# A change to a kernel

A Trainium2 kernel in raw Bass. Each change is traced through the code before it is run; then its result is given, and at the end why.

## The inputs

From the reference program:

~~~python
kernel_name = 'mk_dlrm_tower_d1_rec_r8_03b613'
~~~

The reference program's inputs, by name, type and shape:

~~~text
r_dense_proj: float32 [2048, 128]
ids: int32 [2048, 26]
tbl_0: float32 [12500, 128]
tbl_1: float32 [12500, 128]
tbl_2: float32 [125000, 128]
tbl_3: float32 [1000, 128]
tbl_4: float32 [12500, 128]
tbl_5: float32 [12500, 128]
tbl_6: float32 [12500, 128]
tbl_7: float32 [1250, 128]
tbl_8: float32 [12500, 128]
tbl_9: float32 [1250, 128]
tbl_10: float32 [1250, 128]
tbl_11: float32 [12500, 128]
tbl_12: float32 [1000, 128]
tbl_13: float32 [1000, 128]
tbl_14: float32 [1000, 128]
tbl_15: float32 [1250, 128]
tbl_16: float32 [1000, 128]
tbl_17: float32 [1000, 128]
tbl_18: float32 [1000, 128]
tbl_19: float32 [1000, 128]
tbl_20: float32 [1000, 128]
tbl_21: float32 [1250, 128]
tbl_22: float32 [1250, 128]
tbl_23: float32 [1250, 128]
tbl_24: float32 [12500, 128]
tbl_25: float32 [1250, 128]
W_top1: float32 [607, 512]
b_top1: float32 [512]
W_top2: float32 [512, 256]
b_top2: float32 [256]
W_top3: float32 [256, 1]
~~~

## The kernel

This version passes the check below.

~~~python
import concourse.bass as bass
from concourse import mybir
from contextlib import ExitStack
P = 128
TABLE_ROWS = [12500, 12500, 125000, 1000, 12500, 12500, 12500, 1250, 12500, 1250, 1250, 12500, 1000,
              1000, 1000, 1250, 1000, 1000, 1000, 1000, 1000, 1250, 1250, 1250, 12500, 1250]
BATCH, D, H1, H2 = 2048, 128, 512, 256
FEATURES = len(TABLE_ROWS)
VECS = FEATURES + 1
TILES = BATCH // P
PAIRS = TILES // 2
COLS = 2 * P
HC1, HALVES = H1 // P, COLS // P
STEPS = [([4, 13, 14], 8), ([15, 17, 18], 8), ([19, 20, 21], 8), ([26], 10)]
SEL_P = 125
NSEL = sum(len(fs) for fs, _ in STEPS)
STEP_AT = [sum(len(fs) for fs, _ in STEPS[:q]) for q in range(len(STEPS))]
WIDEST = max(len(fs) for fs, _ in STEPS)
SPREAD_SLOTS = 2
HOT_SLOTS = 3
SELECTIONS = [(0, 0), (1, 0), (0, 1), (1, 1), (0, 2), (0, 3), (1, 2), (1, 3)]
STEP_ORDER = [0, 1, 3, 2]
SELECTIONS += [(i, q) for i in range(2, PAIRS) for q in STEP_ORDER]
PLACES = SPREAD_SLOTS + 3
PLACE_OF = [0, 1, 2, 3, 0, 4, 1, 0] + [(u + 1) % SPREAD_SLOTS for u in range(8, len(SELECTIONS))]
EARLY_IDS = 4
CHUNKS_BEFORE = [sum(STEPS[q][1] for _, q in SELECTIONS[:u]) for u in range(len(SELECTIONS) + 1)]
STAGES = 3
GROUPS = [[1, 2, 3, 5], [6, 7, 8, 9], [10, 11, 12, 16], [22, 23, 24, 25]]
NGROUPS = len(GROUPS)
NGATHER = sum(len(g) for g in GROUPS)
SLOT_OF_GROUP = [sum(len(g) for g in GROUPS[:k]) for k in range(NGROUPS)]
ORDER = [0] + [f for fs, _ in STEPS for f in fs] + [f for g in GROUPS for f in g]
assert sorted(ORDER) == list(range(VECS))
SEL_POS, GATHER_POS = 1, 1 + NSEL
N_PER = VECS - 1
RECTANGLES = [[(0, 8, 11, 27)],
              [(8, 17, 17, 27), (0, 4, 4, 11), (0, 3, 1, 4)],
              [(17, 22, 22, 27), (8, 12, 12, 17), (4, 8, 8, 11), (4, 7, 5, 8), (8, 11, 9, 12),
               (12, 16, 13, 17), (17, 21, 18, 22), (22, 26, 23, 27)]]
PLACED = []
CHUNK_SIZES = []
for _k, _rectangles in enumerate(RECTANGLES):
    _row = 0
    for _n0, _n1, _m0, _m1 in _rectangles:
        PLACED.append((_k, _row, (_n0, _n1, _m0, _m1)))
        _row += (_n1 - _n0) * (_m1 - _m0)
    CHUNK_SIZES.append(_row)
NPAIRCHUNKS = len(CHUNK_SIZES)
LAST_BY_SP, LAST_BY_POOL = (0, 1, 4, 5, 6, 7), (2, 3, 8, 9, 10, 11)
PACK = 16 * len(PLACED)
GRAM_ROWS = 16
PIECES, PIECE_ROWS = 8, 4
VEC_SLOTS = 4
UNIT_USES = HC1 + HALVES
LAST_USES = (PAIRS - 1) * UNIT_USES
AFTER_GROUPS = (LAST_USES - 3, LAST_USES - 1)
DENSE_SLOTS = 3
def pair_row(n, m):
    return D + n * N_PER - n * (n - 1) // 2 + (m - n - 1)
def weight_rows():
    for k, row, (n0, n1, m0, m1) in PLACED:
        for n in range(n0, n1):
            for m in range(max(m0, n + 1), m1):
                a, b = sorted((ORDER[n], ORDER[m]))
                yield k, row + (n - n0) * (m1 - m0) + (m - m0), pair_row(a, b)
def last_step_of(i):
    return max(u for u, (j, _) in enumerate(SELECTIONS) if j == i)
def place_before(u):
    return max((v for v in range(u) if PLACE_OF[v] == PLACE_OF[u]), default=None)
def use_of_place(u):
    return PLACE_OF[:u + 1].count(PLACE_OF[u])
def chunks_of(i, q):
    u = SELECTIONS.index((i, q))
    out = [("select", u, c) for c in range(STEPS[q][1])]
    more = [("spread", u + 2)] if EARLY_IDS <= u + 2 < len(SELECTIONS) else []
    at = 1 if u + 2 <= 6 else 6
    return out[:at] + more + out[at:] + [("evict", u, 0), ("evict", u, 1)]
def products_of(t, pieces):
    return [("products", t, piece) for piece in pieces]
def split_of(unit):
    return [("split", unit, k) for k in range(NPAIRCHUNKS)]
def clump(t, g):
    before, after = [], []
    i, second = divmod(t, 2)
    if second and i >= 2:
        before = {3: [("hidden1", i - 1, 0)]}.get(g, [])
        after = {0: [("hidden2", i - 2, 1)]}.get(g, [])
    if t == 4:
        before = {1: [("hidden1", 0, 0)], 2: [("hidden1", 0, 2)]}.get(g, [])
        after = {1: [("hidden1", 0, 1)], 2: [("hidden1", 0, 3)], 3: [("hidden2", 0, 0)]}.get(g, [])
    elif not second and i >= 2:
        before = {0: [("hidden1", i - 2, 1)], 1: [("hidden1", i - 2, 2)], 2: [("hidden1", i - 2, 3)]}.get(g, [])
        after = {3: [("hidden2", i - 2, 0)]}.get(g, [])
    if g == 0 and not second and i >= 2:
        before = [("copy", t - 2, 1)] + before
    mine = products_of(t - 1, (2 * g, 2 * g + 1)) if t else []
    if t and (g == 1 or g == 3 and (not second or t < 3)):
        mine.append(("copy", t - 1, g // 2))
    return before + [("group", t, g)] + mine + after
def plan():
    def weave(chunks, clumps):
        out, n = [], 0
        for step in chunks:
            out.append(step)
            if step[0] == "select":
                n += 1
                out += clumps.get(n, [])
        return out
    last = PAIRS - 1
    out = [("lead",)] + [(part, k) for k in range(3) for part in ("table_hi", "table_lo")]
    early = {at: [("table_hi", k)] for at, k in ((4, 3), (8, 4), (12, 5), (16, 6), (20, 7), (24, 8), (29, 9))}
    early.update({at: [("table_lo", k)] for at, k in ((6, 3), (10, 4), (14, 5), (18, 6), (22, 7), (27, 8), (33, 9))})
    for at, step in ((20, clump(0, 0)), (24, clump(0, 1)), (28, clump(0, 2)), (31, clump(0, 3))):
        early[at] = early.get(at, []) + step
    out += weave(chunks_of(0, 0) + chunks_of(1, 0) + chunks_of(0, 1) + chunks_of(1, 1) + chunks_of(0, 2) + chunks_of(0, 3),
                 early) + [("w1",)]
    out += weave(chunks_of(1, 2) + chunks_of(1, 3), {1: clump(1, 0), 4: clump(1, 1), 7: clump(1, 2), 18: clump(1, 3)})
    for i in range(2, PAIRS):
        t = 2 * i
        first = {4 * g + 4: clump(t - 1, g) for g in range(NGROUPS)}
        second = {at: clump(t, g) for g, at in enumerate((10, 13, 16, 18))}
        if i == 2:
            first = {2 * g + 2: clump(2, g) for g in range(NGROUPS)}
            first.update({2 * g + 10: clump(3, g) for g in range(NGROUPS)})
            for k, step in enumerate(split_of(0)):
                second[11 + k] = [step] + second.get(11 + k, [])
        else:
            for k, step in enumerate(split_of(i - 2)):
                first[13 + k] = [step]
        if i == last:
            second = {10: [("copy", t - 2, 1), ("group", t, 0)] + products_of(t - 1, (0, 1)) + [("hidden1", i - 2, 1)]
                      + products_of(t - 1, (2, 3)) + [("copy", t - 1, 0)],
                      13: [("group", t, 1)] + products_of(t - 1, (4, 5)) + [("hidden1", i - 2, 2)]
                      + products_of(t - 1, (6, 7)) + [("copy", t - 1, 1)],
                      16: [("hidden1", i - 2, 3), ("group", t, 2)],
                      18: [("group", t, 3), ("hidden2", i - 2, 0)]}
        out += weave(chunks_of(i, 0) + chunks_of(i, 1), first)
        out += weave(chunks_of(i, 3) + chunks_of(i, 2), second)
    t, unit = TILES - 1, last - 1
    out += [("group", t, 0)] + products_of(t - 1, (0, 1)) + [("hidden2", last - 2, 1)]
    out += products_of(t - 1, (2, 3)) + [("copy", t - 1, 0), ("dense", last, 0)]
    out += products_of(t - 1, (4, 5)) + [("group", t, 1)] + products_of(t - 1, (6, 7)) + [("copy", t - 1, 1)]
    out += split_of(unit) + [("group", t, 2), ("dense", last, 1), ("hidden1", unit, 0), ("group", t, 3)]
    out += [("hidden1", unit, 1)] + products_of(t, (0, 1)) + [("dense", last, 2)] + products_of(t, (2, 3))
    out += [("copy", t, 0), ("dense", last, 3)] + products_of(t, (4, 5)) + [("hidden1", unit, 2)]
    out += products_of(t, (6, 7)) + [("copy", t, 1), ("hidden1", unit, 3), ("last_split", 0)]
    out += [("hidden2", unit, 0), ("hidden2", unit, 1), ("last_split", 1)]
    out += [("last_hidden1", 0), ("last_split", 2), ("last_hidden1", 1), ("last_hidden1", 2)]
    return out + [("hidden2", last, s) for s in range(HALVES)]
PLAN = plan()
EVICTS = [step[1:] for step in PLAN if step[0] == "evict"]
def evicted(u, s):
    return EVICTS.index((u, s)) + 1
def use_of(unit, k):
    return unit * UNIT_USES + k
def dlrm_tower(nc, dense_t, ids_gather, ids_select, tables, w1_pairs, w1_dense_rows, w1_tail_rows, w2, small_cols, b2, w3, out):
    f32, f32r, i32 = mybir.dt.float32, mybir.dt.float32r, mybir.dt.int32
    ALU = mybir.AluOpType
    ACT = mybir.ActivationFunctionType
    ctx = ExitStack()
    with ctx:
        def sb(name, shape, dt=f32):
            return ctx.enter_context(nc.sbuf_tensor(name, shape, dt))
        def bank(name):
            return ctx.enter_context(nc.psum_tensor(name, [P, 512], f32))
        def sem(name):
            return ctx.enter_context(nc.semaphore(name))
        ident = sb("ident", [P, P])
        row8_i, row10_i = sb("row8_i", [P, 8], i32), sb("row10_i", [P, 10], i32)
        row8, row10 = sb("row8", [P, 8]), sb("row10", [P, 10])
        ids_all = sb("ids_all", [P, TILES, FEATURES], i32)
        spread = sb("spread", [P, SPREAD_SLOTS, WIDEST * COLS], i32)
        onehot = sb("onehot", [P, HOT_SLOTS, WIDEST * COLS], f32r)
        hi8, lo8 = sb("hi8", [P, 9, 8 * D], f32r), sb("lo8", [P, 9, 8 * D], f32r)
        hi10, lo10 = sb("hi10", [P, 10 * D], f32r), sb("lo10", [P, 10 * D], f32r)
        gathered = sb("gathered", [P, 2, NGATHER, D])
        dense = sb("dense", [P, DENSE_SLOTS, COLS])
        vecs = sb("vecs", [P, VEC_SLOTS, P, VECS])
        products_all = sb("products", [P, N_PER, P])
        packed = sb("packed", [P, NPAIRCHUNKS, COLS])
        packed_hi = sb("packed_hi", [P, NPAIRCHUNKS, COLS], f32r)
        packed_lo = sb("packed_lo", [P, NPAIRCHUNKS, COLS], f32r)
        w1_hi = sb("w1_hi", [P, NPAIRCHUNKS, H1], f32r)
        w1_lo = sb("w1_lo", [P, NPAIRCHUNKS, H1], f32r)
        w1_dense = sb("w1_dense", [P, H1])
        w2_sb = sb("w2_sb", [P, HC1, H2])
        small = sb("small", [P, HC1])
        hidden = sb("hidden", [P, HC1 + 2, COLS])
        b2_row, w3_row = hidden[:, HC1, :], hidden[:, HC1 + 1, :]
        y = sb("y", [P, TILES])
        stage = products_all[:, :, :].rearrange("p m b -> p (m b)")[:, 0:STAGES * 8 * D] \
            .rearrange("p (k d) -> p k d", k=STAGES)
        raw10 = hidden[:, :, :].rearrange("p c b -> p (c b)")[:, 0:10 * D]
        w1_raw = products_all[:, :, :].rearrange("p m b -> p (m b)")[:, 0:NPAIRCHUNKS * H1] \
            .rearrange("p (k n) -> p k n", n=H1)
        packed_last = vecs[:, (TILES - 3) % VEC_SLOTS, :, :].rearrange("p b n -> p (b n)")[:, 0:NPAIRCHUNKS * COLS] \
            .rearrange("p (k b) -> p k b", k=NPAIRCHUNKS)
        w1_tail = dense[:, DENSE_SLOTS - H1 // COLS:DENSE_SLOTS, :].rearrange("p c b -> p (c b)")
        bank_s = [bank(f"bank_s{k}") for k in range(4)]
        bank_m = bank("bank_m")
        bank_t = bank("bank_t")
        bank_g = [bank(f"bank_g{k}") for k in range(2)]
        s_ident0, s_ident, s_iota, s_rows = sem("s_ident0"), sem("s_ident"), sem("s_iota"), sem("s_rows")
        s_ids, s_small, s_w1d, s_w1p, s_w2 = sem("s_ids"), sem("s_small"), sem("s_w1d"), sem("s_w1p"), sem("s_w2")
        s_raw = [sem(f"s_raw{k}") for k in range(NSEL)]
        s_hi, s_lo = sem("s_hi"), sem("s_lo")
        s_w1_hi, s_w1_lo, s_w1sum = sem("s_w1_hi"), sem("s_w1_lo"), sem("s_w1sum")
        s_spread = [sem(f"s_spread{k}") for k in range(PLACES)]
        s_dense = [sem(f"s_dense{k}") for k in range(DENSE_SLOTS)]
        s_gath = [[sem(f"s_gath{s}_{g}") for g in range(NGROUPS)] for s in range(2)]
        s_onehot, s_sel, s_ev = sem("s_onehot"), sem("s_sel"), sem("s_ev")
        s_t, s_t_act = sem("s_t"), sem("s_t_act")
        s_g, s_g_act, s_g_dve = sem("s_g"), sem("s_g_act"), sem("s_g_dve")
        s_pack = [sem(f"s_pack{s}") for s in range(2)]
        s_last = [sem(f"s_last{k}") for k in range(NPAIRCHUNKS)]
        s_last_pool = [sem(f"s_last_pool{k}") for k in range(NPAIRCHUNKS)]
        s_packed_hi, s_packed_lo = sem("s_packed_hi"), sem("s_packed_lo")
        s_mlp, s_m_act, s_m_dve, s_biased = sem("s_mlp"), sem("s_m_act"), sem("s_m_dve"), sem("s_biased")
        s_rows2 = sem("s_rows2")
        s_out = sem("s_out")
        block = ctx.enter_context(nc.Block())
        def table_of(k):
            if k < 9:
                return hi8[:, k, :], lo8[:, k, :], stage[:, k % STAGES, :], 8
            return hi10[:, :], lo10[:, :], raw10, 10
        def selected_bank(u, j):
            return bank_s[2 * (u % 2) + j // 2], (j % 2) * COLS
        def mlp_bank(use):
            if use in AFTER_GROUPS:
                return bank_t
            return bank_m if use < LAST_USES else bank_s[(use - LAST_USES) % 4]
        def load_table(engine, k):
            f = [f for fs, _ in STEPS for f in fs][k]
            _, _, raw, chunks = table_of(k)
            src = tables[f - 1].rearrange("(p c) d -> p (c d)", c=chunks)
            lead = SEL_P // 16 * 16
            if STAGES <= k < 9:
                engine.wait_ge(s_lo, k - STAGES + 1)
            engine.dma_start(raw[0:lead, :], src[0:lead, :]).then_inc(s_raw[k], 16)
            engine.dma_start(raw[lead:SEL_P, :], src[lead:SEL_P, :]).then_inc(s_raw[k], 16)
        def products(t):
            return products_all[32 * (t % 2):32 * (t % 2) + N_PER, :, :]
        def pack_part(engine, t, n):
            k, row, (n0, n1, m0, m1) = PLACED[n]
            s = t % 2
            to = packed if t < TILES - 2 else packed_last
            return engine.dma_start(to[row:row + (n1 - n0) * (m1 - m0), k, s * P:(s + 1) * P],
                                    products(t)[n0:n1, m0 - 1:m1 - 1, :])
        def ids_of(u, partitions):
            n = len(STEPS[SELECTIONS[u][1]][0])
            place = PLACE_OF[u]
            if place < SPREAD_SLOTS:
                ids = spread[0:partitions, place, 0:n * COLS]
            elif place == SPREAD_SLOTS + 1:
                ids = packed[0:partitions, 0:n, :].rearrange("p n b -> p (n b)").bitcast(i32)
            else:
                first = 0 if place == SPREAD_SLOTS else HC1 - n
                ids = w2_sb[0:partitions, first:first + n, :].rearrange("p n b -> p (n b)").bitcast(i32)
            return ids.rearrange("p (n b) -> p n b", n=n)
        def load_spread(engine, u):
            i, q = SELECTIONS[u]
            n = len(STEPS[q][0])
            if place_before(u) is not None:
                engine.wait_ge(s_onehot, CHUNKS_BEFORE[place_before(u) + 1])
            engine.dma_start(ids_of(u, P), ids_select[i:i + 1, STEP_AT[q]:STEP_AT[q] + n, :].to_broadcast([P, n, COLS])) \
                .then_inc(s_spread[PLACE_OF[u]], 16)
        @block.sync
        def _(sp):
            def load_dense(i):
                if i >= DENSE_SLOTS:
                    sp.wait_ge(s_mlp, use_of(i - DENSE_SLOTS, HC1 - 1) + 1)
                sp.dma_start(dense[:, i % DENSE_SLOTS, :], dense_t[:, i * COLS:(i + 1) * COLS]) \
                    .then_inc(s_dense[i % DENSE_SLOTS], 16)
            def pack(t):
                sp.wait_ge(s_g_act, 2 * t + 2)
                sp.wait_ge(s_g_dve, 2 * t + 2)
                if t >= TILES - 2:
                    for n in LAST_BY_SP:
                        pack_part(sp, t, n).then_inc(s_last[PLACED[n][0]], 16)
                    return
                if t >= 2 and t % 2 == 0:
                    sp.wait_ge(s_packed_lo, t // 2 * NPAIRCHUNKS)
                for n in range(len(PLACED)):
                    pack_part(sp, t, n).then_inc(s_pack[t % 2], 16)
            sp.dma_start(ids_all[:, :, :], ids_gather).then_inc(s_ids, 16)
            load_spread(sp, 0)
            for k in range(3):
                load_table(sp, k)
            load_spread(sp, 1)
            load_dense(0)
            for k in range(3, 10):
                load_table(sp, k)
                if k in (5, 7):
                    load_spread(sp, 2 + (k - 5) // 2)
            sp.dma_start(w1_dense[:, :], w1_dense_rows).then_inc(s_w1d, 16)
            sp.dma_start(w1_tail, w1_tail_rows).then_inc(s_w1d, 16)
            sp.dma_start(small[:, :], small_cols).then_inc(s_small, 16)
            sp.wait_ge(s_lo, 9)
            sp.dma_start(w1_raw, w1_pairs).then_inc(s_w1p, 16)
            sp.wait_ge(s_onehot, CHUNKS_BEFORE[max(u for u in range(len(SELECTIONS)) if PLACE_OF[u] >= SPREAD_SLOTS) + 1])
            sp.dma_start(w2_sb[:, :, :], w2).then_inc(s_w2, 16)
            sp.wait_ge(s_w1sum, 1)
            load_dense(1)
            sp.dma_start(b2_row, b2.to_broadcast([P, H2])).then_inc(s_rows2, 16)
            sp.dma_start(w3_row, w3.to_broadcast([P, H2])).then_inc(s_rows2, 16)
            for t in range(TILES):
                pack(t)
                if t % 2 == 1 and t // 2 + 2 < PAIRS:
                    load_dense(t // 2 + 2)
            sp.wait_ge(s_m_dve, TILES)
            sp.dma_start(out.rearrange("(p t) o -> p (t o)", t=TILES), y[:, :]).then_inc(s_out, 16)
            sp.wait_ge(s_out, 16)
        @block.gpsimd
        def _(pool):
            pool.memset(ident[:, :], 0.0).then_inc(s_ident0, 1)
            pool.iota(row8_i[:, :], pattern=[[1, 8]], base=0, channel_multiplier=8).then_inc(s_iota, 1)
            pool.iota(row10_i[:, :], pattern=[[1, 10]], base=0, channel_multiplier=10).then_inc(s_iota, 1)
            pool.wait_ge(s_ident0, 1)
            pool.affine_select(out=ident[:, :], in_=ident[:, :], compare_op=ALU.not_equal, fill=1.0,
                               base=0, pattern=[[-1, P]], channel_multiplier=1).then_inc(s_ident, 1)
            pool.wait_ge(s_ids, 16)
            for t in range(TILES):
                for g, features in enumerate(GROUPS):
                    if t >= 2:
                        pool.wait_ge(s_t, (t - 2) * NGROUPS + g + 1)
                    for j, f in enumerate(features):
                        pool.indirect_dma_start(
                            out=gathered[:, t % 2, SLOT_OF_GROUP[g] + j, :], out_offset=None, in_=tables[f - 1][:, :],
                            in_offset=bass.IndirectOffsetOnAxis(ap=ids_all[:, t, f - 1:f], axis=0)) \
                            .then_inc(s_gath[t % 2][g], 16)
            for t in (TILES - 2, TILES - 1):
                pool.wait_ge(s_g_act, 2 * t + 2)
                pool.wait_ge(s_g_dve, 2 * t + 2)
                for n in LAST_BY_POOL:
                    pack_part(pool, t, n).then_inc(s_last_pool[PLACED[n][0]], 16)
        @block.tensor
        def _(pe):
            def select(u, c):
                i, q = SELECTIONS[u]
                features, chunks = STEPS[q]
                if c == 0:
                    if u >= 2:
                        pe.wait_ge(s_ev, evicted(u - 2, 1))
                number = CHUNKS_BEFORE[u] + c
                pe.wait_ge(s_onehot, number + 1)
                for j in range(len(features)):
                    hi, lo, _, _ = table_of(STEP_AT[q] + j)
                    if i == 0 and c == 0:
                        pe.wait_ge(s_lo, STEP_AT[q] + j + 1)
                    dst, at = selected_bank(u, j)
                    for part in (hi, lo):
                        last = nc.tensor.matmul(dst[:, at:at + COLS], part[0:SEL_P, c * D:(c + 1) * D],
                                                onehot[0:SEL_P, number % HOT_SLOTS, j * COLS:(j + 1) * COLS],
                                                start=part is hi and c == 0 and at == 0,
                                                stop=part is lo and c == chunks - 1, skip_group_check=True)
                last.then_inc(s_sel, 1)
            def group(t, g):
                u = t * NGROUPS + g
                if u == 0:
                    pe.wait_ge(s_ident, 1)
                if u >= 1:
                    pe.wait_ge(s_t_act, u)
                n = len(GROUPS[g])
                pe.wait_ge(s_gath[t % 2][g], 16 * n * (t // 2 + 1))
                for j in range(n):
                    last = nc.tensor.transpose(bank_t[:, j * P:(j + 1) * P],
                                               gathered[:, t % 2, SLOT_OF_GROUP[g] + j, :], ident[:, :])
                last.then_inc(s_t, 1)
            def multiply(t, piece):
                i, s = divmod(t, 2)
                h, rows = piece // 4, range(piece % 4 * PIECE_ROWS, (piece % 4 + 1) * PIECE_ROWS)
                if piece == 0:
                    pe.wait_ge(s_t_act, (t + 1) * NGROUPS)
                    pe.wait_ge(s_ev, evicted(last_step_of(i), s))
                if piece % 4 == 0 and t >= 1:
                    pe.wait_ge(s_g_act, 2 * t + h - 1)
                    pe.wait_ge(s_g_dve, 2 * t + h - 1)
                for r in rows:
                    for j in range(4):
                        b = h * 64 + j * GRAM_ROWS + r
                        last = nc.tensor.matmul(bank_g[h][32 * j:32 * j + N_PER, r * N_PER:(r + 1) * N_PER],
                                                vecs[:, t % VEC_SLOTS, b, 0:N_PER], vecs[:, t % VEC_SLOTS, b, 1:VECS],
                                                start=True, stop=True)
                if piece % 4 == 3:
                    last.then_inc(s_g, 1)
            def dense_part(unit, c):
                first = use_of(unit, c) >= LAST_USES
                return nc.tensor.matmul(mlp_bank(use_of(unit, c))[:, 0:COLS], w1_dense[:, c * P:(c + 1) * P],
                                        dense[:, unit % DENSE_SLOTS, :], start=first, stop=not first)
            def last_dense(unit, c):
                if c == 0:
                    pe.wait_ge(s_ev, len(EVICTS))
                dense_part(unit, c)
            def pair_products(dst, k, c, start, stop):
                rows = CHUNK_SIZES[k]
                for n, (w, x) in enumerate(((w1_hi, packed_hi), (w1_lo, packed_hi), (w1_hi, packed_lo))):
                    last = nc.tensor.matmul(dst[:, 0:COLS], w[0:rows, k, c * P:(c + 1) * P], x[0:rows, k, :],
                                            start=start and n == 0, stop=stop and n == 2)
                return last
            def hidden1_part(unit, c):
                use = use_of(unit, c)
                if c == 0:
                    if unit == 0:
                        pe.wait_ge(s_w1sum, 1)
                        pe.wait_ge(s_w1_lo, 1)
                if use in AFTER_GROUPS:
                    pe.wait_ge(s_t_act, TILES * NGROUPS)
                elif c > 0:
                    pe.wait_ge(s_m_act, unit * HC1 + c)
                elif unit > 0:
                    pe.wait_ge(s_m_dve, unit * HALVES)
                for k in range(NPAIRCHUNKS):
                    if c == 0:
                        pe.wait_ge(s_packed_lo, unit * NPAIRCHUNKS + k + 1)
                    pair_products(mlp_bank(use), k, c, k == 0, False)
                dense_part(unit, c).then_inc(s_mlp, 1)
            def last_hidden1(k):
                pe.wait_ge(s_packed_lo, (PAIRS - 1) * NPAIRCHUNKS + k + 1)
                for c in range(HC1):
                    last = pair_products(mlp_bank(use_of(PAIRS - 1, c)), k, c, False, k == NPAIRCHUNKS - 1)
                    if k == NPAIRCHUNKS - 1:
                        last.then_inc(s_mlp, 1)
            def hidden2_part(unit, half):
                use = use_of(unit, HC1 + half)
                if unit == 0 and half == 0:
                    pe.wait_ge(s_w2, 16)
                if half > 0 and unit < PAIRS - 2:
                    pe.wait_ge(s_m_dve, unit * HALVES + half)
                for k in range(HC1):
                    if half == 0:
                        ready = HC1 if unit < PAIRS - 2 else max(k + 1, HC1 - 1) if unit < PAIRS - 1 else k + 1
                        pe.wait_ge(s_m_act, unit * HC1 + ready)
                    last = nc.tensor.matmul(mlp_bank(use)[:, 0:H2], hidden[:, k, half * P:(half + 1) * P],
                                            w2_sb[:, k, :], start=k == 0, stop=k == HC1 - 1)
                last.then_inc(s_mlp, 1)
            for step in PLAN:
                if step[0] == "select":
                    select(*step[1:])
                elif step[0] == "group":
                    group(*step[1:])
                elif step[0] == "products":
                    multiply(*step[1:])
                elif step[0] == "dense":
                    last_dense(*step[1:])
                elif step[0] == "hidden1":
                    hidden1_part(*step[1:])
                elif step[0] == "last_hidden1":
                    last_hidden1(*step[1:])
                elif step[0] == "hidden2":
                    hidden2_part(*step[1:])
        @block.scalar
        def _(act):
            def store(dst, src):
                return nc.scalar.activation(dst, src, ACT.Copy)
            def split_table(k):
                hi, _, raw, _ = table_of(k)
                act.wait_ge(s_raw[k], 32)
                store(hi[0:SEL_P, :], raw[0:SEL_P, :]).then_inc(s_hi, 1)
            def evict(u, s):
                i, q = SELECTIONS[u]
                act.wait_ge(s_sel, CHUNKS_BEFORE[u + 1])
                t = 2 * i + s
                if t >= VEC_SLOTS:
                    act.wait_ge(s_g, 2 * (t - VEC_SLOTS) + 2)
                n = len(STEPS[q][0])
                pos = SEL_POS + STEP_AT[q]
                j = 0
                while j < n:
                    src, at = selected_bank(u, j)
                    run = min(n - j, 2 - at // COLS)
                    last = store(vecs[:, t % VEC_SLOTS, :, pos + j:pos + j + run].rearrange("p b n -> p n b"),
                                 src[:, at:at + run * COLS].rearrange("p (n b) -> p n b", n=run)[:, :, s * P:(s + 1) * P])
                    j += run
                last.then_inc(s_ev, 1)
            def store_group(t, g):
                i, s = divmod(t, 2)
                u = t * NGROUPS + g
                n, pos = len(GROUPS[g]), GATHER_POS + SLOT_OF_GROUP[g]
                act.wait_ge(s_t, u + 1)
                if g == 0:
                    if t >= VEC_SLOTS:
                        act.wait_ge(s_g, 2 * (t - VEC_SLOTS) + 2)
                    act.wait_ge(s_dense[i % DENSE_SLOTS], 16 * (i // DENSE_SLOTS + 1))
                    store(vecs[:, t % VEC_SLOTS, :, 0], dense[:, i % DENSE_SLOTS, s * P:(s + 1) * P])
                store(vecs[:, t % VEC_SLOTS, :, pos:pos + n].rearrange("p b n -> p n b"),
                      bank_t[:, 0:n * P].rearrange("p (n b) -> p n b", n=n)).then_inc(s_t_act, 1)
            def store_products(t, h):
                if h == 0:
                    if t > 1:
                        act.wait_ge(s_pack[t % 2], PACK * (t // 2))
                    elif t == 0:
                        act.wait_ge(s_w1_lo, 1)
                act.wait_ge(s_g, 2 * t + h + 1)
                for j in (0, 1):
                    b = h * 64 + j * GRAM_ROWS
                    last = store(products(t)[:, :, b:b + GRAM_ROWS],
                                 bank_g[h][32 * j:32 * j + N_PER, 0:GRAM_ROWS * N_PER]
                                 .rearrange("p (r m) -> p m r", r=GRAM_ROWS))
                last.then_inc(s_g_act, 1)
            def split(unit, k):
                if k == 0:
                    for s in range(2):
                        act.wait_ge(s_pack[s], PACK * (unit + 1))
                    if unit > 0:
                        act.wait_ge(s_mlp, use_of(unit - 1, HC1 - 1) + 1)
                rows = CHUNK_SIZES[k]
                store(packed_hi[0:rows, k, :], packed[0:rows, k, :]).then_inc(s_packed_hi, 1)
            def last_split(k):
                for who, done in ((LAST_BY_SP, s_last), (LAST_BY_POOL, s_last_pool)):
                    count = sum(PLACED[n][0] == k for n in who)
                    if count:
                        act.wait_ge(done[k], 2 * 16 * count)
                if k == 0:
                    act.wait_ge(s_mlp, use_of(PAIRS - 2, HC1 - 1) + 1)
                rows = CHUNK_SIZES[k]
                store(packed_hi[0:rows, k, :], packed_last[0:rows, k, :]).then_inc(s_packed_hi, 1)
            def relu(use, dst, col):
                act.wait_ge(s_mlp, use + 1)
                nc.scalar.activation(dst, mlp_bank(use)[:, 0:COLS], ACT.Relu, bias=small[:, col:col + 1]).then_inc(s_m_act, 1)
            def hidden_part(unit, k):
                if unit == 0 and k == 0:
                    act.wait_ge(s_small, 16)
                    act.wait_ge(s_lo, NSEL)
                relu(use_of(unit, k), hidden[:, k, :], k)
            for step in PLAN:
                if step[0] == "evict":
                    evict(*step[1:])
                elif step[0] == "group":
                    store_group(*step[1:])
                elif step[0] == "copy":
                    store_products(*step[1:])
                elif step[0] == "spread":
                    load_spread(act, *step[1:])
                elif step[0] == "table_hi":
                    split_table(*step[1:])
                elif step[0] == "w1":
                    act.wait_ge(s_w1p, 16)
                    store(w1_hi[:, :, :], w1_raw).then_inc(s_w1_hi, 1)
                elif step[0] == "split":
                    split(*step[1:])
                elif step[0] == "last_split":
                    last_split(*step[1:])
                elif step[0] == "hidden1":
                    hidden_part(*step[1:])
                elif step == ("last_hidden1", NPAIRCHUNKS - 1):
                    for k in range(HC1):
                        hidden_part(PAIRS - 1, k)
        @block.vector
        def _(dve):
            dve.wait_ge(s_iota, 2)
            nc.vector.tensor_copy(row8[:, :], row8_i[:, :])
            nc.vector.tensor_copy(row10[:, :], row10_i[:, :]).then_inc(s_rows, 1)
            dve.wait_ge(s_rows, 1)
            def split_table(k):
                hi, lo, raw, _ = table_of(k)
                dve.wait_ge(s_hi, k + 1)
                nc.vector.tensor_tensor(lo[0:SEL_P, :], raw[0:SEL_P, :], hi[0:SEL_P, :].bitcast(f32),
                                        ALU.subtract).then_inc(s_lo, 1)
            def build(number):
                if number >= CHUNKS_BEFORE[-1]:
                    return
                u = max(u for u in range(len(SELECTIONS)) if CHUNKS_BEFORE[u] <= number)
                c, chunks, n = number - CHUNKS_BEFORE[u], STEPS[SELECTIONS[u][1]][1], len(STEPS[SELECTIONS[u][1]][0])
                if c == 0:
                    dve.wait_ge(s_spread[PLACE_OF[u]], 16 * use_of_place(u))
                if number >= HOT_SLOTS:
                    dve.wait_ge(s_sel, number - HOT_SLOTS + 1)
                rows = row8 if chunks == 8 else row10
                nc.vector.tensor_scalar(
                    onehot[0:SEL_P, number % HOT_SLOTS, 0:n * COLS].rearrange("p (k b) -> p k b", k=n),
                    ids_of(u, SEL_P),
                    rows[0:SEL_P, c:c + 1], None, ALU.is_equal).then_inc(s_onehot, 1)
            def store_products(t, h):
                if h == 0 and t > 1:
                    dve.wait_ge(s_pack[t % 2], PACK * (t // 2))
                dve.wait_ge(s_g, 2 * t + h + 1)
                for j in (2, 3):
                    b = h * 64 + j * GRAM_ROWS
                    last = nc.vector.tensor_copy(products(t)[:, :, b:b + GRAM_ROWS],
                                                 bank_g[h][32 * j:32 * j + N_PER, 0:GRAM_ROWS * N_PER]
                                                 .rearrange("p (r m) -> p m r", r=GRAM_ROWS))
                last.then_inc(s_g_dve, 1)
            def split(unit, k):
                dve.wait_ge(s_packed_hi, unit * NPAIRCHUNKS + k + 1)
                rows = CHUNK_SIZES[k]
                nc.vector.tensor_tensor(packed_lo[0:rows, k, :], packed[0:rows, k, :],
                                        packed_hi[0:rows, k, :].bitcast(f32), ALU.subtract).then_inc(s_packed_lo, 1)
            def last_split(k):
                rows = CHUNK_SIZES[k]
                dve.wait_ge(s_packed_hi, (PAIRS - 1) * NPAIRCHUNKS + k + 1)
                nc.vector.tensor_tensor(packed_lo[0:rows, k, :], packed_last[0:rows, k, :],
                                        packed_hi[0:rows, k, :].bitcast(f32), ALU.subtract).then_inc(s_packed_lo, 1)
            def split_weights():
                dve.wait_ge(s_w1d, 32)
                nc.vector.tensor_tensor(w1_dense[:, :], w1_dense[:, :], w1_tail, ALU.add).then_inc(s_w1sum, 1)
                dve.wait_ge(s_w1_hi, 1)
                nc.vector.tensor_tensor(w1_lo[:, :, :], w1_raw, w1_hi[:, :, :].bitcast(f32), ALU.subtract) \
                    .then_inc(s_w1_lo, 1)
            def output(unit, half):
                use, col = use_of(unit, HC1 + half), unit * HALVES + half
                if col == 0:
                    dve.wait_ge(s_rows2, 32)
                dve.wait_ge(s_mlp, use + 1)
                h = mlp_bank(use)[:, 0:H2]
                nc.vector.tensor_tensor(h, h, b2_row, ALU.add).then_inc(s_biased, 1)
                dve.wait_ge(s_biased, col + 1)
                nc.vector.scalar_tensor_tensor(h, h, 0.0, w3_row, ALU.max, ALU.mult, accum_out=y[:, col:col + 1]) \
                    .then_inc(s_m_dve, 1)
            for step in PLAN:
                if step[0] == "select":
                    u, c = step[1:]
                    build(CHUNKS_BEFORE[u] + c + HOT_SLOTS)
                elif step[0] == "table_lo":
                    split_table(*step[1:])
                elif step[0] == "lead":
                    for number in range(HOT_SLOTS):
                        build(number)
                elif step[0] == "w1":
                    split_weights()
                elif step[0] == "copy":
                    store_products(*step[1:])
                elif step[0] == "split":
                    split(*step[1:])
                elif step[0] == "last_split":
                    last_split(*step[1:])
                elif step[0] == "hidden2":
                    output(*step[1:])
def kernel(**inputs):
    import numpy as np
    from concourse import bacc
    from concourse.bass_utils import run_bass_kernel_spmd
    nc = bacc.Bacc("TRN2", target_bir_lowering=False, num_devices=1, dynamic_dma_scratch_size=4096)
    arrays, aps = {}, {}
    def give(name, a):
        a = np.ascontiguousarray(a)
        arrays[f"in_{name}"] = a
        aps[name] = nc.dram_tensor(f"in_{name}", a.shape, mybir.dt.from_np(a.dtype), kind="ExternalInput").ap()
        return aps[name]
    ids = np.asarray(inputs["ids"]).reshape(P, TILES, FEATURES)
    columns = ids.transpose(2, 1, 0)
    selected = [f - 1 for fs, _ in STEPS for f in fs]
    ids_select = columns[selected].reshape(NSEL, PAIRS, COLS).transpose(1, 0, 2)
    dense_t = np.asarray(inputs["r_dense_proj"]).reshape(P, TILES, D).transpose(2, 1, 0).reshape(D, BATCH)
    w1 = np.asarray(inputs["W_top1"])
    w1_pairs = np.zeros((P, NPAIRCHUNKS, H1), w1.dtype)
    for k, row, at in weight_rows():
        w1_pairs[row, k] = w1[at]
    small = np.asarray(inputs["b_top1"]).reshape(HC1, P).T
    tables = [give(f"tbl_{f}", inputs[f"tbl_{f}"]) for f in range(FEATURES)]
    out = nc.dram_tensor("out_y", (BATCH, 1), mybir.dt.float32, kind="ExternalOutput").ap()
    dlrm_tower(nc, give("dense_t", dense_t), give("ids_gather", ids), give("ids_select", ids_select), tables,
               give("w1_pairs", w1_pairs), give("w1_dense", w1[0:D]), give("w1_tail", w1[D + VECS * N_PER // 2:]),
               give("w2", np.asarray(inputs["W_top2"]).reshape(HC1, P, H2).transpose(1, 0, 2)), give("small", small),
               give("b2", np.asarray(inputs["b_top2"]).reshape(1, H2)), give("w3", np.asarray(inputs["W_top3"]).reshape(1, H2)), out)
    r = run_bass_kernel_spmd(nc, [arrays], core_ids=[0])
    return r.results[0]["out_y"]
~~~

## The check

Each version is built for the chip and then run in the instruction-level simulator with its race detector on. The run must end, and the outputs must be finite and agree with the reference within bounds. A version can fail by a data race, a semaphore race, a deadlock, NaN or inf, wrong values, a read of memory that it has not written, or a refusal by the build. The simulator fills memory that was never written with NaN and refuses most reads of bytes that still belong to an earlier tile.

## Change 1, to the kernel above

~~~diff
--- before.py
+++ after.py
@@ -80,24 +80,27 @@
     return [("products", t, piece) for piece in pieces]
 def split_of(unit):
     return [("split", unit, k) for k in range(NPAIRCHUNKS)]
-def clump(t, g):
+def dense_leads(unit, c):
+    return c == 2 if unit else c % 2 == 1
+def clump(t, h):
+    i, second = divmod(t, 2)
     before, after = [], []
-    i, second = divmod(t, 2)
-    if second and i >= 2:
-        before = {3: [("hidden1", i - 1, 0)]}.get(g, [])
-        after = {0: [("hidden2", i - 2, 1)]}.get(g, [])
     if t == 4:
-        before = {1: [("hidden1", 0, 0)], 2: [("hidden1", 0, 2)]}.get(g, [])
-        after = {1: [("hidden1", 0, 1)], 2: [("hidden1", 0, 3)], 3: [("hidden2", 0, 0)]}.get(g, [])
-    elif not second and i >= 2:
-        before = {0: [("hidden1", i - 2, 1)], 1: [("hidden1", i - 2, 2)], 2: [("hidden1", i - 2, 3)]}.get(g, [])
-        after = {3: [("hidden2", i - 2, 0)]}.get(g, [])
-    if g == 0 and not second and i >= 2:
-        before = [("copy", t - 2, 1)] + before
-    mine = products_of(t - 1, (2 * g, 2 * g + 1)) if t else []
-    if t and (g == 1 or g == 3 and (not second or t < 3)):
-        mine.append(("copy", t - 1, g // 2))
-    return before + [("group", t, g)] + mine + after
+        before, after = [("hidden1", 0, 2 * h)], [("hidden1", 0, 2 * h + 1)]
+    elif t == 5 and h == 0:
+        before, after = [("hidden2", 0, 0)], [("hidden2", 0, 1)]
+    elif second and i >= 2:
+        before = [("hidden1", i - 1, 0)] * h
+        after = [("hidden2", i - 2, 1)] * (1 - h)
+    elif i >= 2:
+        before = [("hidden1", i - 2, 1 + 2 * h)]
+        after = [("hidden2", i - 2, 0)] if h else [("hidden1", i - 2, 2)]
+    return before + pair_of_groups(t, h, t - 1, h) + after
+def pair_of_groups(t, h, done, half):
+    first, second = products_of(done, (4 * half, 4 * half + 1)), products_of(done, (4 * half + 2, 4 * half + 3))
+    if done < 0:
+        return [("group", t, 2 * h), ("group", t, 2 * h + 1)]
+    return [("group", t, 2 * h)] + first + [("group", t, 2 * h + 1)] + second + [("copy", done, half)]
 def plan():
     def weave(chunks, clumps):
         out, n = [], 0
@@ -111,39 +114,29 @@
     out = [("lead",)] + [(part, k) for k in range(3) for part in ("table_hi", "table_lo")]
     early = {at: [("table_hi", k)] for at, k in ((4, 3), (8, 4), (12, 5), (16, 6), (20, 7), (24, 8), (29, 9))}
     early.update({at: [("table_lo", k)] for at, k in ((6, 3), (10, 4), (14, 5), (18, 6), (22, 7), (27, 8), (33, 9))})
-    for at, step in ((20, clump(0, 0)), (24, clump(0, 1)), (28, clump(0, 2)), (31, clump(0, 3))):
+    for at, step in ((24, clump(0, 0)), (31, clump(0, 1))):
         early[at] = early.get(at, []) + step
     out += weave(chunks_of(0, 0) + chunks_of(1, 0) + chunks_of(0, 1) + chunks_of(1, 1) + chunks_of(0, 2) + chunks_of(0, 3),
                  early) + [("w1",)]
-    out += weave(chunks_of(1, 2) + chunks_of(1, 3), {1: clump(1, 0), 4: clump(1, 1), 7: clump(1, 2), 18: clump(1, 3)})
+    out += weave(chunks_of(1, 2) + chunks_of(1, 3), {3: clump(1, 0), 18: clump(1, 1)})
     for i in range(2, PAIRS):
         t = 2 * i
-        first = {4 * g + 4: clump(t - 1, g) for g in range(NGROUPS)}
-        second = {at: clump(t, g) for g, at in enumerate((10, 13, 16, 18))}
+        first = {6: clump(t - 1, 0), 13: clump(t - 1, 1)}
+        second = {10: clump(t, 0), 17: clump(t, 1)}
         if i == 2:
-            first = {2 * g + 2: clump(2, g) for g in range(NGROUPS)}
-            first.update({2 * g + 10: clump(3, g) for g in range(NGROUPS)})
-            for k, step in enumerate(split_of(0)):
-                second[11 + k] = [step] + second.get(11 + k, [])
+            first = {3: clump(2, 0), 7: clump(2, 1), 11: clump(3, 0), 15: clump(3, 1)}
+            second.update({7 + k: [step] for k, step in enumerate(split_of(0))})
         else:
-            for k, step in enumerate(split_of(i - 2)):
-                first[13 + k] = [step]
-        if i == last:
-            second = {10: [("copy", t - 2, 1), ("group", t, 0)] + products_of(t - 1, (0, 1)) + [("hidden1", i - 2, 1)]
-                      + products_of(t - 1, (2, 3)) + [("copy", t - 1, 0)],
-                      13: [("group", t, 1)] + products_of(t - 1, (4, 5)) + [("hidden1", i - 2, 2)]
-                      + products_of(t - 1, (6, 7)) + [("copy", t - 1, 1)],
-                      16: [("hidden1", i - 2, 3), ("group", t, 2)],
-                      18: [("group", t, 3), ("hidden2", i - 2, 0)]}
+            first.update({10 + k: [step] for k, step in enumerate(split_of(i - 2))})
         out += weave(chunks_of(i, 0) + chunks_of(i, 1), first)
         out += weave(chunks_of(i, 3) + chunks_of(i, 2), second)
     t, unit = TILES - 1, last - 1
     out += [("group", t, 0)] + products_of(t - 1, (0, 1)) + [("hidden2", last - 2, 1)]
-    out += products_of(t - 1, (2, 3)) + [("copy", t - 1, 0), ("dense", last, 0)]
-    out += products_of(t - 1, (4, 5)) + [("group", t, 1)] + products_of(t - 1, (6, 7)) + [("copy", t - 1, 1)]
-    out += split_of(unit) + [("group", t, 2), ("dense", last, 1), ("hidden1", unit, 0), ("group", t, 3)]
+    out += products_of(t - 1, (2, 3)) + [("copy", t - 1, 0), ("group", t, 1), ("dense", last, 0)]
+    out += products_of(t - 1, (4, 5)) + [("dense", last, 1)] + products_of(t - 1, (6, 7)) + [("copy", t - 1, 1)]
+    out += split_of(unit) + [("group", t, 2), ("hidden1", unit, 0), ("group", t, 3)]
     out += [("hidden1", unit, 1)] + products_of(t, (0, 1)) + [("dense", last, 2)] + products_of(t, (2, 3))
-    out += [("copy", t, 0), ("dense", last, 3)] + products_of(t, (4, 5)) + [("hidden1", unit, 2)]
+    out += [("copy", t, 0), ("hidden1", unit, 2)] + products_of(t, (4, 5)) + [("dense", last, 3)]
     out += products_of(t, (6, 7)) + [("copy", t, 1), ("hidden1", unit, 3), ("last_split", 0)]
     out += [("hidden2", unit, 0), ("hidden2", unit, 1), ("last_split", 1)]
     out += [("last_hidden1", 0), ("last_split", 2), ("last_hidden1", 1), ("last_hidden1", 2)]
@@ -199,8 +192,8 @@
         w1_tail = dense[:, DENSE_SLOTS - H1 // COLS:DENSE_SLOTS, :].rearrange("p c b -> p (c b)")
         bank_s = [bank(f"bank_s{k}") for k in range(4)]
         bank_m = bank("bank_m")
-        bank_t = bank("bank_t")
-        bank_g = [bank(f"bank_g{k}") for k in range(2)]
+        bank_t = [bank(f"bank_t{k}") for k in range(2)]
+        bank_g = bank("bank_g")
         s_ident0, s_ident, s_iota, s_rows = sem("s_ident0"), sem("s_ident"), sem("s_iota"), sem("s_rows")
         s_ids, s_small, s_w1d, s_w1p, s_w2 = sem("s_ids"), sem("s_small"), sem("s_w1d"), sem("s_w1p"), sem("s_w2")
         s_raw = [sem(f"s_raw{k}") for k in range(NSEL)]
@@ -228,7 +221,7 @@
             return bank_s[2 * (u % 2) + j // 2], (j % 2) * COLS
         def mlp_bank(use):
             if use in AFTER_GROUPS:
-                return bank_t
+                return bank_t[0]
             return bank_m if use < LAST_USES else bank_s[(use - LAST_USES) % 4]
         def load_table(engine, k):
             f = [f for fs, _ in STEPS for f in fs][k]
@@ -359,12 +352,12 @@
                 u = t * NGROUPS + g
                 if u == 0:
                     pe.wait_ge(s_ident, 1)
-                if u >= 1:
-                    pe.wait_ge(s_t_act, u)
+                if u >= 2:
+                    pe.wait_ge(s_t_act, u - 1)
                 n = len(GROUPS[g])
                 pe.wait_ge(s_gath[t % 2][g], 16 * n * (t // 2 + 1))
                 for j in range(n):
-                    last = nc.tensor.transpose(bank_t[:, j * P:(j + 1) * P],
+                    last = nc.tensor.transpose(bank_t[g % 2][:, j * P:(j + 1) * P],
                                                gathered[:, t % 2, SLOT_OF_GROUP[g] + j, :], ident[:, :])
                 last.then_inc(s_t, 1)
             def multiply(t, piece):
@@ -373,19 +366,19 @@
                 if piece == 0:
                     pe.wait_ge(s_t_act, (t + 1) * NGROUPS)
                     pe.wait_ge(s_ev, evicted(last_step_of(i), s))
-                if piece % 4 == 0 and t >= 1:
-                    pe.wait_ge(s_g_act, 2 * t + h - 1)
-                    pe.wait_ge(s_g_dve, 2 * t + h - 1)
+                if piece % 4 == 0 and 2 * t + h >= 1:
+                    pe.wait_ge(s_g_act, 2 * t + h)
+                    pe.wait_ge(s_g_dve, 2 * t + h)
                 for r in rows:
                     for j in range(4):
                         b = h * 64 + j * GRAM_ROWS + r
-                        last = nc.tensor.matmul(bank_g[h][32 * j:32 * j + N_PER, r * N_PER:(r + 1) * N_PER],
+                        last = nc.tensor.matmul(bank_g[32 * j:32 * j + N_PER, r * N_PER:(r + 1) * N_PER],
                                                 vecs[:, t % VEC_SLOTS, b, 0:N_PER], vecs[:, t % VEC_SLOTS, b, 1:VECS],
                                                 start=True, stop=True)
                 if piece % 4 == 3:
                     last.then_inc(s_g, 1)
             def dense_part(unit, c):
-                first = use_of(unit, c) >= LAST_USES
+                first = use_of(unit, c) >= LAST_USES or dense_leads(unit, c)
                 return nc.tensor.matmul(mlp_bank(use_of(unit, c))[:, 0:COLS], w1_dense[:, c * P:(c + 1) * P],
                                         dense[:, unit % DENSE_SLOTS, :], start=first, stop=not first)
             def last_dense(unit, c):
@@ -410,11 +403,16 @@
                     pe.wait_ge(s_m_act, unit * HC1 + c)
                 elif unit > 0:
                     pe.wait_ge(s_m_dve, unit * HALVES)
+                leads = dense_leads(unit, c)
+                if leads:
+                    dense_part(unit, c)
                 for k in range(NPAIRCHUNKS):
                     if c == 0:
                         pe.wait_ge(s_packed_lo, unit * NPAIRCHUNKS + k + 1)
-                    pair_products(mlp_bank(use), k, c, k == 0, False)
-                dense_part(unit, c).then_inc(s_mlp, 1)
+                    last = pair_products(mlp_bank(use), k, c, k == 0 and not leads, leads and k == NPAIRCHUNKS - 1)
+                if not leads:
+                    last = dense_part(unit, c)
+                last.then_inc(s_mlp, 1)
             def last_hidden1(k):
                 pe.wait_ge(s_packed_lo, (PAIRS - 1) * NPAIRCHUNKS + k + 1)
                 for c in range(HC1):
@@ -484,7 +482,7 @@
                     act.wait_ge(s_dense[i % DENSE_SLOTS], 16 * (i // DENSE_SLOTS + 1))
                     store(vecs[:, t % VEC_SLOTS, :, 0], dense[:, i % DENSE_SLOTS, s * P:(s + 1) * P])
                 store(vecs[:, t % VEC_SLOTS, :, pos:pos + n].rearrange("p b n -> p n b"),
-                      bank_t[:, 0:n * P].rearrange("p (n b) -> p n b", n=n)).then_inc(s_t_act, 1)
+                      bank_t[g % 2][:, 0:n * P].rearrange("p (n b) -> p n b", n=n)).then_inc(s_t_act, 1)
             def store_products(t, h):
                 if h == 0:
                     if t > 1:
@@ -495,7 +493,7 @@
                 for j in (0, 1):
                     b = h * 64 + j * GRAM_ROWS
                     last = store(products(t)[:, :, b:b + GRAM_ROWS],
-                                 bank_g[h][32 * j:32 * j + N_PER, 0:GRAM_ROWS * N_PER]
+                                 bank_g[32 * j:32 * j + N_PER, 0:GRAM_ROWS * N_PER]
                                  .rearrange("p (r m) -> p m r", r=GRAM_ROWS))
                 last.then_inc(s_g_act, 1)
             def split(unit, k):
@@ -574,11 +572,13 @@
             def store_products(t, h):
                 if h == 0 and t > 1:
                     dve.wait_ge(s_pack[t % 2], PACK * (t // 2))
+                elif h == 0 and t == 0:
+                    dve.wait_ge(s_w1_lo, 1)
                 dve.wait_ge(s_g, 2 * t + h + 1)
                 for j in (2, 3):
                     b = h * 64 + j * GRAM_ROWS
                     last = nc.vector.tensor_copy(products(t)[:, :, b:b + GRAM_ROWS],
-                                                 bank_g[h][32 * j:32 * j + N_PER, 0:GRAM_ROWS * N_PER]
+                                                 bank_g[32 * j:32 * j + N_PER, 0:GRAM_ROWS * N_PER]
                                                  .rearrange("p (r m) -> p m r", r=GRAM_ROWS))
                 last.then_inc(s_g_dve, 1)
             def split(unit, k):
~~~

### Trace

1. The hunks, in order.
- `dense_leads` is new. `clump(t, h)` now yields two clumps per tile, and `pair_of_groups` emits two groups, one half's products and that half's copy.
- `plan()`: clump positions, split positions and the tail order change.
- PSUM: `bank_t` becomes two banks, `bank_g` becomes one; `mlp_bank` returns `bank_t[0]`.
- `group` waits `s_t_act >= u - 1` and writes `bank_t[g % 2]`.
- `multiply` waits `s_g_act`/`s_g_dve >= 2t+h` and writes `bank_g`.
- `dense_part`/`hidden1_part`: the dense matmul may lead the accumulation group.
- `store_group` and both `store_products` use the new banks; the vector one gains `dve.wait_ge(s_w1_lo, 1)`.

2. PSUM space: 4 `bank_s` + `bank_m` + 2 `bank_t` + 1 `bank_g` = 8 banks of `[P, 512]` fp32, which is all 8 and the same total as before.

3. Does a transpose overwrite an unread `bank_t`? Groups u and u-2 share a bank, because g % 2 equals u % 2 (four groups per tile). `pe.wait_ge(s_t_act, u - 1)` means groups 0..u-2 are stored. For u=2 the count is 1, so group 0 is out; for u=63 it is 62, so group 61 is out. u=0 and u=1 take fresh banks. ScalarE reading one bank while TensorE writes the other is no collision. Closed by that wait.

4. Does `bank_g` survive sharing? Half number n = 2t+h waits for both copy counters to reach n, so halves 0..n-1 have left. For (0,0) the count is 0 and no wait is made; (0,1) waits 1; (15,1) waits 31. The wait sits at pieces 0 and 4, the first of each half. Columns reach 16*26 = 416, inside 512. ScalarE reads quadrants 0,1 and VectorE 2,3 of the bank together; the Trainium skill's PSUM page says accesses in different quadrants of a bank may coincide. Each product is a single start/stop matmul, so cleared bits cost nothing.

5. Can the tighter wait deadlock? Every engine walks `PLAN`, so each wait must point to an earlier step.
- `pair_of_groups` puts `("copy", done, half)` after the half's four pieces and before the next clump. Products (1,0) in `clump(2, 0)` at select 3 of i=2 need copy (0,1), emitted in `clump(1, 1)`.
- Tail: products (14,0) need copy (13,1), from `clump(14, 1)` at 17. Pieces 4,5 of 14 follow copy (14,0). Products (15,0) follow copy (14,1); piece 4 of 15 follows copy (15,0) and hidden1 (6,2).
Every tile's two copies are present once.

6. Do evictions meet an unfinished `vecs` slot wait? Evict of (2,0) waits `s_g` 2 for t=4 and 4 for t=5. Products(1) end in `clump(2, 1)` at select 7, before the evicts after select 8. For i=3, t=7 needs `s_g` 8: products(3), done in `clump(4, 1)` at 17 of the preceding loop. The middle trips i=4 (t=8 needs products(4), `clump(5, 1)` at 13 of i=3) repeat it. All earlier.

7. Splits and packing. For i=2, splits are at second 7, 8, 9 and `clump(4, 0)` with hidden1 (0,0) at 10. Keys do not collide. For i>=3 splits of unit i-2 sit at first 10..12 and `clump(2i-1, 1)`, holding hidden1 (i-2,0), at 13.
Split(i-2) needs pack(2i-3), which follows copy (2i-3,1) in `clump(2i-2, 1)` of the previous loop. It also needs hidden1 (i-3,3), in that same clump (unit 0: t=4, h=1).
SP's `load_dense(3)` after pack(3) waits on hidden1 (0,3), in `clump(4, 1)`; its consumer is group (6,0). pack(4) needs split(0) only, and copy (6,0) comes two loops later. No cycle.

8. Top-layer order. Unit 0: hidden1 0,1 in `clump(4, 0)`, 2,3 in `clump(4, 1)`, hidden2 0,1 in `clump(5, 0)`, then hidden1 (1,0) in `clump(5, 1)`, whose `s_m_dve >= 2` refers to those outputs. Unit 1: c=1 and c=2 around `clump(6, 0)`, c=3 and hidden2 (1,0) around `clump(6, 1)`, hidden2 (1,1) in `clump(7, 0)`. Unit 5's hidden2 (5,1) and all of unit 6 are explicit in the tail. Ascending use order holds, so `s_mlp` counts still name the right use.

9. Does a leading dense matmul accumulate correctly? For unit 0, c=1 and 3, and later c=2: dense has `start=True, stop=False`; pairs get `k == 0 and not leads` = False, so they add; the last has stop True. Otherwise pair k=0 starts and dense stops. The `s_m_act` wait precedes the leading write to `bank_m`. c=0 never leads, so the `s_w1sum` wait at (0,0) already covers `w1_dense`.
`dense` itself: products of tile 2*unit waited on `s_t_act`, behind ScalarE's `s_dense` wait. `load_dense` waits on hidden1 (.,3)'s increment; the TensorE page states that matmuls complete in program order, so the earlier dense reads are over. Unit 7 keeps start True through `LAST_USES`.

10. `bank_t[0]` for uses 39 and 41: hidden1 (6,3) waits `s_t_act >= 64`, so every group is stored. hidden2 (6,1) follows hidden2 (6,0), which waits `s_m_act` 28 at k=3, after relu 39 read the bank. hidden2 (6,0) in `bank_m` has relu 38 behind it through the count 27 at k=0. Closed.

11. Do products overwrite `w1_raw` or table staging? They alias. Copy (0,0) follows the `w1` step, and both engines now wait `s_w1_lo >= 1`; VectorE raises it earlier in its own queue, so it cannot hang. Tile 1 uses other partitions behind that wait.

12. Moved tail parts: dense (7,1) runs after dense (7,0), which waits `s_ev >= len(EVICTS)`, so `bank_s[1]` is free. last_split(0) still follows hidden1 (6,3), as its `s_mlp` wait needs. `packed_last` uses vecs slot 1 (tile 13), done before pack(14).

13. Early part: `clump(0, h)` has done = -1 and returns only groups; keys 24 (after table_hi 7) and 31 lie within 50 selects. Keys 3 and 18 lie within 18.

14. Weighing: the riskiest access is the single `bank_g`, written again after each half, closed by `s_g_act`/`s_g_dve >= 2t+h` with the copy placed earlier in the plan. No fault was found; the forecast is a pass.

Verdict before the run: it passes the check (chance of passing: 90 in 100).

### Result

The version passed the check. It also gave the right result on a Trainium2 chip.

## Why change 1 passed

A near version failed with a data race:

~~~text
RaceCondition: Single-core race (core 0)
WRITE(products) without proper synchronization with prior op READ(products) which is DVE instruction #67, but this WRITE is only synchronized with DVE instructions through #65.
Prior Instruction I-6646 : DVE TensorTensor wait:S[s_w1_hi]>=1 out=[dt.float32r@w1_lo_set:[[1536, 128], [1, 1536]]] in=[dt.float32@products_set:[[3328, 128], [1, 1536]], dt.float32@w1_hi_set:[[1536, 128], [1, 1536]]] op=AluOpType.subtract  update:S[s_w1_lo]++1
Current Instruction I-6654 : DVE TensorCopy wait:S[s_g]>=1 out=[dt.float32@products_set+32:[[3328, 26], [128, 26], [1, 16]]] in=[dt.float32@bank_g_set+32768:[[512, 26], [1, 26], [26, 16]]] 
~~~

From that version to this one:

~~~diff
--- before.py
+++ after.py
@@ -573,4 +573,6 @@
                 if h == 0 and t > 1:
                     dve.wait_ge(s_pack[t % 2], PACK * (t // 2))
+                elif h == 0 and t == 0:
+                    dve.wait_ge(s_w1_lo, 1)
                 dve.wait_ge(s_g, 2 * t + h + 1)
                 for j in (2, 3):
~~~

The easiest place to break was the first copy into `products`, because `w1_raw` is a view of the same bytes. `split_weights` reads `w1_raw` into `w1_lo`; VectorE's `store_products(0, 0)` then overwrites its partitions 0 to 25. The near version lacks `elif h == 0 and t == 0:` with `dve.wait_ge(s_w1_lo, 1)`, the only lines that differ. Its message names that pair: I-6646 reads `products`, I-6654 writes it, ordered only through DVE #65 while the read is #67.

The rule, from the message: queue order on VectorE does not order a write after an earlier read; a wait or an explicit drain must.

In the starting kernel a chain did this, likely unnoticed. Copy (0,0) followed four selects of `(1, 2)`. The fourth needs a one-hot built after the `w1` step, since builds run `HOT_SLOTS` = 3 ahead, so `s_g` came behind the subtract. The change moves products (0,0) to select 3, whose one-hots were all built before `w1`; `s_g >= 1` then proves nothing about the subtract. The added wait restores the order.

The single `bank_g` is kept right by `pe.wait_ge(s_g_act, 2 * t + h)` and its `s_g_dve` twin.

The trace in hindsight. The forecast was right. Step 11 decided it: it found the aliasing and the new wait, but did not show why `s_g` stopped sufficing, and step 14 ranked `bank_g` riskier.

Step 7, "pack(4) needs split(0) only", is false: `t // 2 * NPAIRCHUNKS` is 6, so it needs split(0) and split(1). Split(1) stands at 10 to 12 of i=3, and copy (6,0) at 6 of i=4, so no cycle follows.

Step 13, "24 (after table_hi 7)", is inexact: key 24 carries `table_hi` 8; 7 is at 20.

Step 5, "Every engine walks `PLAN`", is too wide: TensorE, ScalarE and VectorE walk it, while `block.sync` and `block.gpsimd` run loops of their own, so their waits need the separate look that step 7 gives to SP.

The pass settles the simulator's doubts on bank reuse, waits and leading dense matmuls; the chip's right result is reported separately.

To carry over. When a schedule change moves work earlier onto a buffer that aliases another, find which semaphore chain ordered the old reader before the new writer, even on one VectorE queue, and check that the moved step still stands behind it.
